# A change to a kernel

A Trainium2 kernel in raw Bass. Each change is traced through the code before it is run; then its result is given, and at the end why.

## The inputs

From the reference program:

~~~python
kernel_name = 'mk_hybrid_d1_jaxref_r8_ea57d9'
~~~

The reference program's inputs, by name, type and shape:

~~~text
L0_attn_a_x: float32 [4, 512, 128]
L0_attn_a_log_Lam_real: float32 [64]
L0_attn_a_Lam_imag: float32 [64]
L0_attn_a_B_real: float32 [64, 128]
L0_attn_a_B_imag: float32 [64, 128]
L0_attn_a_C_real: float32 [128, 64]
L0_attn_a_C_imag: float32 [128, 64]
L0_attn_a_D: float32 [128]
L0_attn_a_log_dt: float32 [1]
L0_attn_a_W_out: float32 [128, 128]
L0_attn_a_b_out: float32 [128]
L0_attn_b_Wq: float32 [128, 1024]
L0_attn_b_Wk: float32 [128, 1024]
L0_attn_b_Wv: float32 [128, 1024]
L0_attn_b_Wo: float32 [1024, 128]
L0_attn_b_rel_bias_table: float32 [32, 16]
L0_ffn_router_w: float32 [8, 128]
L0_ffn_w_gate: float32 [8, 128, 256]
L0_ffn_w_up: float32 [8, 128, 256]
L0_ffn_w_down: float32 [8, 256, 128]
~~~

## The kernel

This version passes the check below. Parts that the changes do not touch are left out, as marked.

~~~python
import math
from contextlib import ExitStack
import concourse.bass as bass
from concourse import mybir
import numpy as np
F32 = mybir.dt.float32
F32R = mybir.dt.float32r
U32 = mybir.dt.uint32
ACT = mybir.ActivationFunctionType
ALU = mybir.AluOpType
P = 128
BANK = 512
MAGIC = 1.5 * 2.0**23
GRID = 1.5 * 2.0**10
TWO_PI_1 = 6.28125
TWO_PI_2 = float(np.float32(round((2 * math.pi - TWO_PI_1) * 2**20) / 2**20))
TWO_PI_3 = float(2 * math.pi - TWO_PI_1 - TWO_PI_2)
PI_BELOW = 3.1415925
LN_EPS = 1e-5
GATE_EPS = 1e-10
NEG_START = 3.0e38
def build(nc, t, out):
    B, S, D = t["x"].shape
    N = t["lam_re"].shape[0]
    E, _, FH = t["w_gate"].shape
    NB, H = t["table"].shape
    DK = t["Wq"].shape[1] // H
    TILES = B * S // P
    QT = S // P
    CH = TILES // QT
    PAIRS = H // 2
    STEPS = H * QT
    MT = FH // P
    EW = 2 * FH + MT * D
    BAND = S + (QT - 1) * P
    assert D == P and 2 * N == P and 2 * DK == P and S == BANK and MT == 2 and CH == B
    with ExitStack() as ctx:
        def sem(name):
            return ctx.enter_context(nc.semaphore(name))
        def sb_in(stack, name, shape, dt=F32):
            return stack.enter_context(nc.sbuf_tensor(name, shape, dt))
        def sb(name, shape, dt=F32):
            return sb_in(ctx, name, shape, dt)
        bank = [ctx.enter_context(nc.psum_tensor(f"bank{i}", [P, BANK], F32)) for i in range(8)]
# ... lines 45 to 62 left out
        wvh = sb("wv_hi", [P, H * DK], F32R)
        wvl = sb("wv_lo", [P, H * DK], F32R)
# ... lines 65 to 138 left out
        bias_dram = nc.dram_tensor("bias_rows", (H, 2 * BANK), F32, kind="Internal").ap()
# ... lines 140 to 158 left out
        def ln_sems(k):
            return {n: sem(f"ln{k}_{n}") for n in ("dve", "sd", "xn", "t", "hi", "lo")}
        LN = [ln_sems(k) for k in range(4)]
        def moe_sems(k):
            names = ("lg", "rt", "ex", "ld0", "ld1", "sp", "w", "g", "u", "sg", "mul", "hi", "hl", "d", "acc", "gc")
            return {n: sem(f"moe{k}_{n}") for n in names}
        MOE = [moe_sems(k) for k in range(2)]
# ... lines 166 to 174 left out
        a_ev = sem("a_ev")
        a_pv = sem("a_pv")
        a_o = sem("a_o")
        a_xb = sem("a_xb")
        a_vp = sem("a_vp")
        a_va = sem("a_va")
        a_vd = sem("a_vd")
        a_wo = sem("a_wo")
        a_x = sem("a_x")
        s_out = sem("s_out")
        def three(pe, dst, lh, ll, rh, rl, start=True, stop=True):
            nc.tensor.matmul(dst, lh, rh, start=start, stop=False)
            nc.tensor.matmul(dst, lh, rl, start=False, stop=False)
            return nc.tensor.matmul(dst, ll, rh, start=False, stop=stop)
        def ln_vector(dve, k, ready):
            q, n_done = LN[k], [0]
            def link(ins):
                n_done[0] += 1
                ins.then_inc(q["dve"], 1)
                dve.wait_ge(q["dve"], n_done[0])
# ... lines 195 to 201 left out
            link(last)
            link(nc.vector.tensor_scalar(var[:, :], mv[:, :, 1], LN_EPS, None, ALU.add))
            dve.wait_ge(q["sd"], 1)
            link(nc.vector.reciprocal(rstd[:, :], sd[:, :]))
            link(nc.vector.tensor_tensor(newt[:, :], rstd[:, :], rstd[:, :], ALU.mult))
            link(nc.vector.tensor_tensor(newt[:, :], newt[:, :], var[:, :], ALU.mult))
            link(nc.vector.tensor_scalar(newt[:, :], newt[:, :], -0.5, 1.5, ALU.mult, ALU.add))
            link(nc.vector.tensor_tensor(rstd[:, :], rstd[:, :], newt[:, :], ALU.mult))
            for c in range(CH):
# ... lines 211 to 214 left out
            for c in range(CH):
                dve.wait_ge(q["hi"], c + 1)
                sl = slice(c * BANK, (c + 1) * BANK)
                nc.vector.tensor_tensor(xl[:, sl], bank[6 + c % 2][:, :], xh[:, sl].bitcast(F32),
                                        ALU.subtract).then_inc(q["lo"], 1)
        def ln_scalar(act, k):
            q = LN[k]
            act.wait_ge(q["dve"], 3)
            nc.scalar.activation(sd[:, :], var[:, :], ACT.Sqrt).then_inc(q["sd"], 1)
            for c in range(CH):
                act.wait_ge(q["t"], c + 1)
                nc.scalar.copy(xh[:, c * BANK:(c + 1) * BANK], bank[6 + c % 2][:, :]).then_inc(q["hi"], 1)
        def ln_tensor(pe, k):
            q = LN[k]
            for c in range(CH):
                pe.wait_ge(q["xn"], c + 1)
                if c >= 2:
                    pe.wait_ge(q["lo"], c - 1)
                for j in range(QT):
                    last = nc.tensor.transpose(bank[6 + c % 2][:, j * P:(j + 1) * P], xn[:, c * QT + j, :], ident[:, :])
                last.then_inc(q["t"], 1)
        def moe_tensor(pe, k):
            q = MOE[k]
            pe.wait_ge(LN[2 * k + 1]["lo"], CH)
            for n in range(TILES):
                tok = slice(n * P, (n + 1) * P)
                last = three(pe, bank[4][:, n * E:(n + 1) * E], xh[:, tok], xl[:, tok], rwh[:, :], rwl[:, :])
            last.then_inc(q["lg"], 1)
            def gate_up(i, j, first):
                s, par, c = 8 * i + j, j // CH, j % CH
                tok = slice(c * BANK, (c + 1) * BANK)
                if c == 0:
                    pe.wait_ge(q["w"], 2 * i + par + 1)
                for m in range(MT):
                    if not (first and j == 0):
                        pe.wait_ge(q["mul"], 2 * s - 1 + m)
                    for w, name in ((0, "g"), (1, "u")):
                        col = slice(w * FH + m * P, w * FH + (m + 1) * P)
                        three(pe, bank[2 * m + w][:, :], w_hi[:, par, col], w_lo[:, par, col], xh[:, tok],
                              xl[:, tok]).then_inc(q[name], 1)
            def down(i, j, first):
                s, jj = 8 * i + j - 1, (j - 1) % 8
                par, buf = jj // CH, jj % 2
                pe.wait_ge(q["hl"], 2 * s + 2)
                if not (first and j <= 2):
                    pe.wait_ge(q["acc"], s - 1)
                elif j == 1:
                    pe.wait_ge(q["rt"], 1)
                for n in range(QT):
                    dst = bank[4 + buf][:, n * P:(n + 1) * P]
                    for m in range(MT):
                        tok = slice(n * P, (n + 1) * P)
                        col = slice(2 * FH + m * D, 2 * FH + (m + 1) * D)
                        last = three(pe, dst, hid_hi[:, buf, m, tok], hid_lo[:, buf, m, tok], w_hi[:, par, col],
                                     w_lo[:, par, col], start=(m == 0), stop=(m == MT - 1))
                last.then_inc(q["d"], 1)
            def body(i, first):
                for j in range(8):
                    gate_up(i, j, first)
                    if not (first and j == 0):
                        down(i, j, first)
            body(0, True)
# ... lines 277 to 279 left out
        def moe_scalar(act, k):
# ... lines 281 to 283 left out
            def body(i, first):
                for j in range(8):
                    s, buf = 8 * i + j, j % 2
                    for m in range(MT):
                        act.wait_ge(q["g"], 2 * s + m + 1)
                        if not (first and j == 0):
                            act.wait_ge(q["mul"], 2 * s - 1 + m)
                        nc.scalar.activation(silu[:, m, :], bank[2 * m][:, :], ACT.Silu).then_inc(q["sg"], 1)
                    for m in range(MT):
                        act.wait_ge(q["mul"], 2 * s + m + 1)
                        if not (first and j < 2):
                            act.wait_ge(q["d"], s - 1)
                        nc.scalar.copy(hid_hi[:, buf, m, :], hid[:, m, :]).then_inc(q["hi"], 1)
            body(0, True)
            with act.Fori(1, E // 2) as i:
                body(i, False)
        def moe_vector(dve, k):
            q = MOE[k]
            n_done = [0]
            def link(ins):
                n_done[0] += 1
                ins.then_inc(q["rt"], 1)
                dve.wait_ge(q["rt"], n_done[0])
# ... lines 307 to 315 left out
            dve.wait_ge(q["ex"], 1)
            link(nc.vector.tensor_scalar(gw[:, :, :], gw[:, :, :], 1.0, None, ALU.add))
            link(nc.vector.reciprocal(gw[:, :, :], gw[:, :, :]))
            link(nc.vector.tensor_tensor(gsum[:, :, :], gw[:, :, 0:1], gw[:, :, 1:2], ALU.add))
            link(nc.vector.tensor_scalar(gsum[:, :, :], gsum[:, :, :], GATE_EPS, None, ALU.add))
            link(nc.vector.reciprocal(gsum[:, :, :], gsum[:, :, :]))
            link(nc.vector.tensor_tensor(gw[:, :, :], gw[:, :, :], gsum[:, :, :].to_broadcast([P, TILES, 2]), ALU.mult))
# ... lines 323 to 330 left out
            link(last)
            link(nc.vector.tensor_tensor(gates[:, :, :], pick[:, 0], pick[:, 1], ALU.add))
            def hidden(i, j, first):
                s, buf = 8 * i + j, j % 2
# ... lines 335 to 338 left out
                for m in range(MT):
                    dve.wait_ge(q["sg"], 2 * s + m + 1)
                    dve.wait_ge(q["u"], 2 * s + m + 1)
                    if not (first and j == 0):
                        dve.wait_ge(q["hl"], 2 * s - 1 + m)
                    nc.vector.tensor_tensor(hid[:, m, :], silu[:, m, :], bank[2 * m + 1][:, :],
                                            ALU.mult).then_inc(q["mul"], 1)
                for m in range(MT):
                    dve.wait_ge(q["hi"], 2 * s + m + 1)
                    if not (first and j < 2):
                        dve.wait_ge(q["d"], s - 1)
                    nc.vector.tensor_tensor(hid_lo[:, buf, m, :], hid[:, m, :], hid_hi[:, buf, m, :].bitcast(F32),
                                            ALU.subtract).then_inc(q["hl"], 1)
            def accumulate(i, j, first):
                s, jj = 8 * i + j - 1, (j - 1) % 8
                dve.wait_ge(q["d"], s + 1)
                dve.wait_ge(q["gc"], 2 * i + (1 if j > CH else 0) + (1 if j > 0 else 0))
                if not (first and j <= CH):
                    dve.wait_ge(q["acc"], s - 3)
                for n in range(QT):
                    tile = (jj % CH) * QT + n
                    last = nc.vector.scalar_tensor_tensor(
                        out=x[:, tile, :], in0=bank[4 + jj % 2][:, n * P:(n + 1) * P],
                        scalar=gcol[:, jj // CH, tile:tile + 1], in1=x[:, tile, :], op0=ALU.mult, op1=ALU.add)
                last.then_inc(q["acc"], 1)
            def body(i, first):
                for j in range(8):
                    hidden(i, j, first)
                    if not (first and j == 0):
                        accumulate(i, j, first)
            body(0, True)
            with dve.Fori(1, E // 2) as i:
                body(i, False)
            accumulate(E // 2, 0, False)
        def moe_sync(sp, k):
            q = MOE[k]
            def load(e, par, i, first):
                if not first:
                    sp.wait_ge(q["w"], 2 * i + par - 1)
                ld = q["ld0"] if par == 0 else q["ld1"]
                sp.dma_start(w_raw[:, par, 0:FH], t["w_gate"][e]).then_inc(ld, 16)
                sp.dma_start(w_raw[:, par, FH:2 * FH], t["w_up"][e]).then_inc(ld, 16)
                sp.dma_start(w_raw[:, par, 2 * FH:EW].rearrange("p (m d) -> p m d", m=MT),
                             t["w_down"][e].rearrange("(m p) d -> p m d", p=P)).then_inc(ld, 16)
            for par in range(2):
                load(par, par, 0, True)
            with sp.Fori(1, E // 2) as i:
                for par in range(2):
                    load(2 * i + par, par, i, False)
        def moe_pool(pool, k):
            q = MOE[k]
            def split(i, par, first):
                pool.wait_ge(q["ld0"] if par == 0 else q["ld1"], 48 * i + 48)
                if not first:
                    pool.wait_ge(q["d"], 8 * i + 4 * par - 4)
                nc.gpsimd.tensor_tensor(w_hi[:, par, :], w_raw[:, par, :], ones[:, :].to_broadcast([P, EW]),
                                        ALU.mult).then_inc(q["sp"], 1)
                pool.wait_ge(q["sp"], 2 * i + par + 1)
                nc.gpsimd.tensor_tensor(w_lo[:, par, :], w_raw[:, par, :], w_hi[:, par, :].bitcast(F32),
                                        ALU.subtract).then_inc(q["w"], 1)
            for par in range(2):
                split(0, par, True)
            with pool.Fori(1, E // 2) as i:
                for par in range(2):
                    split(i, par, False)
        def first_batch(b):
            return isinstance(b, int) and b == 0
        LAG = 3
        def at_tensor(pe):
            pe.wait_ge(LN[2]["lo"], CH)
            def head_t(b, h):
                tok = bass.ds(b * S, S)
                if not (first_batch(b) and h == 0):
                    pe.wait_ge(a_lo, b * H + h)
                three(pe, bank[4][:, :], ah[:, h, :], al[:, h, :], xh[:, tok], xl[:, tok]).then_inc(a_q, 1)
            def scores(b, s):
                h, qt, buf = s // QT, s % QT, s % 2
                tok = bass.ds(b * S, S)
                if qt == 0:
                    pe.wait_ge(a_lo, b * H + h + 1)
                if not (first_batch(b) and s < 2):
                    pe.wait_ge(a_m, b * STEPS + s - 1)
                q = slice(qt * P, (qt + 1) * P)
                three(pe, bank[buf][:, :], th[:, h % 2, q], tl[:, h % 2, q], xh[:, tok], xl[:, tok]).then_inc(a_s, 1)
            def transposes(b, s):
                pe.wait_ge(a_n, b * STEPS + s + 1)
                if not (first_batch(b) and s < 2):
                    pe.wait_ge(a_ev, b * STEPS + s - 1)
                for j in range(QT):
                    last = nc.tensor.transpose(bank[2 + s % 2][:, j * P:(j + 1) * P],
                                               prob[s % 4][:, j * P:(j + 1) * P], ident[:, :])
                last.then_inc(a_t, 1)
            def pv(b, g, kt):
                if kt == 0:
                    pe.wait_ge(a_ev, b * STEPS + 8 * g + 8)
                    pe.wait_ge(a_va, b * QT + QT)
                    pe.wait_ge(a_vd, b * QT + QT)
                    if not (first_batch(b) and g == 0):
                        pe.wait_ge(a_o, b * PAIRS + g)
                    if g == 0 and not first_batch(b):
                        pe.wait_ge(a_x, b)
                for r in range(2):
                    h = 2 * g + r
                    last = nc.tensor.matmul(bank[5][r * DK:(r + 1) * DK, :], v[:, kt, h * DK:(h + 1) * DK],
                                            probT[:, g % 2, r, kt, :], start=(kt == 0), stop=(kt == QT - 1))
                if kt == QT - 1:
                    last.then_inc(a_pv, 1)
            def values(b, kt):
                if kt == 0:
                    pe.wait_ge(a_xb, 32 * b + 32)
                for r in range(2):
                    if not (first_batch(b) and kt == 0):
                        pe.wait_ge(a_va if r == 0 else a_vd, b * QT + kt)
                    tok, col = slice(kt * P, (kt + 1) * P), slice(r * BANK, (r + 1) * BANK)
                    three(pe, bank[6 + r][:, :], xbh[:, tok], xbl[:, tok], wvh[:, col], wvl[:, col]).then_inc(a_vp, 1)
            def project(b, qt):
                if qt == 0:
                    pe.wait_ge(a_o, b * PAIRS + PAIRS)
                for g in range(PAIRS):
                    last = nc.tensor.matmul(bank[5][:, qt * P:(qt + 1) * P], oT[:, g, qt * P:(qt + 1) * P],
                                            wo[:, g, :], start=(g == 0), stop=(g == PAIRS - 1))
                if qt == QT - 1:
                    last.then_inc(a_wo, 1)
            def body(b, first):
                head_t(b, 0)
                for s in range(STEPS):
                    g, k = s // 8, s % 8
                    scores(b, s)
                    if s % QT == 1 and s + QT < STEPS:
                        head_t(b, s // QT + 1)
                    if s >= LAG:
                        transposes(b, s - LAG)
                    elif not first:
                        transposes(b - 1, STEPS + s - LAG)
                    if k >= 4:
                        if g > 0:
                            pv(b, g - 1, k - 4)
                        elif not first:
                            pv(b - 1, PAIRS - 1, k - 4)
                    if 8 <= s <= 11:
                        values(b, s - 8)
                    if 9 <= s <= 10 and not first:
                        project(b - 1, 2 * (s - 9))
                        project(b - 1, 2 * (s - 9) + 1)
            body(0, True)
            with pe.Fori(1, B) as b:
                body(b, False)
            for s in range(STEPS - LAG, STEPS):
                transposes(B - 1, s)
            for kt in range(QT):
                pv(B - 1, PAIRS - 1, kt)
            for qt in range(QT):
                project(B - 1, qt)
        def at_vector(dve):
            def low(b, h):
                dve.wait_ge(a_hi, b * H + h + 1)
                nc.vector.tensor_tensor(tl[:, h % 2, :], bank[4][:, :], th[:, h % 2, :].bitcast(F32),
                                        ALU.subtract).then_inc(a_lo, 1)
            def reciprocals(b, s):
                buf = s % 4
                nc.vector.reciprocal(inv[:, buf:buf + 1], total[:, buf:buf + 1]).then_inc(a_r, 1)
            def biased(b, s):
                h, qt, buf = s // QT, s % QT, s % 2
                top_col = BAND - 1 - (QT - 1 - qt) * P
                row_bias = bass.AP(band, h * BAND + top_col, [[H * BAND, P], [-1, S]])
                nc.vector.tensor_tensor_reduce(out=negs[buf], in0=bank[buf][:, :], in1=row_bias,
                                               scale=-1.0, scalar=NEG_START, op0=ALU.add, op1=ALU.min,
                                               accum_out=peak[:, buf:buf + 1]).then_inc(a_m, 1)
            def normalise(b, s):
                buf = s % 4
                dve.wait_ge(a_r, b * STEPS + s + 1)
                nc.vector.tensor_scalar(prob[buf], prob[buf], inv[:, buf:buf + 1], None, ALU.mult).then_inc(a_n, 1)
            def value(b, kt):
                dve.wait_ge(a_vp, b * 2 * QT + 2 * kt + 2)
                if kt == 0 and not first_batch(b):
                    dve.wait_ge(a_pv, b * PAIRS)
                nc.vector.tensor_copy(v[:, kt, BANK:2 * BANK], bank[7][:, :]).then_inc(a_vd, 1)
            def residual(b):
                dve.wait_ge(a_wo, b + 1)
                xb = x[:, bass.ds(b * QT, QT), :].rearrange("p n d -> p (n d)")
                nc.vector.tensor_tensor(xb, bank[5][:, :], xb, ALU.add).then_inc(a_x, 1)
            def body(b, first):
                low(b, 0)
                for s in range(STEPS):
                    dve.wait_ge(a_s, b * STEPS + s + 1)
                    if s >= 2 or not first:
                        dve.wait_ge(a_e, b * STEPS + s - 1)
                    behind = (b, s - 2) if s >= 2 else None if first else (b - 1, STEPS + s - 2)
                    if behind:
                        reciprocals(*behind)
                    biased(b, s)
                    if behind:
                        normalise(*behind)
                    if s % QT == 1 and s + QT < STEPS:
                        low(b, s // QT + 1)
                    if 8 <= s <= 11:
                        value(b, s - 8)
                    if s == 11 and not first:
                        residual(b - 1)
            body(0, True)
            with dve.Fori(1, B) as b:
                body(b, False)
            for s in (STEPS - 2, STEPS - 1):
                dve.wait_ge(a_e, (B - 1) * STEPS + s + 1)
                reciprocals(B - 1, s)
                normalise(B - 1, s)
            residual(B - 1)
        def at_scalar(act):
            def high(b, h):
                act.wait_ge(a_q, b * H + h + 1)
                if not (first_batch(b) and h < 2):
                    act.wait_ge(a_s, b * STEPS + QT * (h - 1))
                nc.scalar.copy(th[:, h % 2, :], bank[4][:, :]).then_inc(a_hi, 1)
            def exponentials(b, s):
                buf = s % 2
                act.wait_ge(a_m, b * STEPS + s + 1)
                if not (first_batch(b) and s < 4):
                    act.wait_ge(a_t, b * STEPS + s - 3)
                nc.scalar.activation(prob[s % 4], negs[buf], ACT.Exp, bias=peak[:, buf:buf + 1], scale=-1.0,
                                     accum_out=total[:, s % 4:s % 4 + 1]).then_inc(a_e, 1)
            def evacuate(b, s):
                g, r, qt = s // 8, (s // QT) % 2, s % QT
                act.wait_ge(a_t, b * STEPS + s + 1)
                if s % 8 == 0 and not (first_batch(b) and g < 2):
                    act.wait_ge(a_pv, b * PAIRS + g - 1)
                nc.scalar.copy(probT[:, g % 2, r, :, qt * P:(qt + 1) * P],
                               bank[2 + s % 2][:, :].rearrange("p (k q) -> p k q", k=QT)).then_inc(a_ev, 1)
            def pair_out(b, g):
                act.wait_ge(a_pv, b * PAIRS + g + 1)
                if g == 0 and not first_batch(b):
                    act.wait_ge(a_wo, b)
                nc.scalar.copy(oT[:, g, :], bank[5][:, :]).then_inc(a_o, 1)
            def value(b, kt):
                act.wait_ge(a_vp, b * 2 * QT + 2 * kt + 1)
                if kt == 0 and not first_batch(b):
                    act.wait_ge(a_pv, b * PAIRS)
                nc.scalar.copy(v[:, kt, 0:BANK], bank[6][:, :]).then_inc(a_va, 1)
            def body(b, first):
                high(b, 0)
                for s in range(STEPS):
                    g, k = s // 8, s % 8
                    if s >= LAG:
                        evacuate(b, s - LAG)
                    elif not first:
                        evacuate(b - 1, STEPS + s - LAG)
                    exponentials(b, s)
                    if s % QT == 1 and s + QT < STEPS:
                        high(b, s // QT + 1)
                    if k == 0:
                        if g > 1:
                            pair_out(b, g - 2)
                        elif not first:
                            pair_out(b - 1, PAIRS + g - 2)
                    if 8 <= s <= 11:
                        value(b, s - 8)
            body(0, True)
            with act.Fori(1, B) as b:
                body(b, False)
            for s in range(STEPS - LAG, STEPS):
                evacuate(B - 1, s)
            for g in (PAIRS - 2, PAIRS - 1):
                pair_out(B - 1, g)
        def at_sync(sp):
            def stage(b, first):
                if not first:
                    sp.wait_ge(a_vp, 2 * QT * b)
                sp.dma_start(xbh[:, :].bitcast(F32), xh[:, bass.ds(b * S, S)].bitcast(F32)).then_inc(a_xb, 16)
                sp.dma_start(xbl[:, :].bitcast(F32), xl[:, bass.ds(b * S, S)].bitcast(F32)).then_inc(a_xb, 16)
            sp.wait_ge(LN[2]["lo"], CH)
            stage(0, True)
            with sp.Fori(1, B) as b:
                stage(b, False)
        def first_buffers_free(eng):
            eng.wait_ge(m_x, CH)
            eng.wait_ge(s_pool, 11)
            eng.wait_ge(bias_out, 16)
        block = ctx.enter_context(nc.Block())
        N_SMALL = 16
        @block.sync
        def _(sp):
            xt = t["x"].rearrange("b (n p) d -> p (b n) d", p=P)
            ot = out.rearrange("b (n p) d -> p (b n) d", p=P)
            for c in range(CH):
                sp.dma_start(x[:, c * QT:(c + 1) * QT, :], xt[:, c * QT:(c + 1) * QT, :]).then_inc(x_in[c], 16)
            small = [
                (ident[:, :], t["ident"]), (iota8[:, :], t["iota8"][0:1, :].to_broadcast([P, E])),
                (times[:, :], t["times"][0:1, :].to_broadcast([P, S])),
                (b_ri[0:N, :], t["B_real"]), (b_ri[N:P, :], t["B_imag"]),
                (b_ir[0:N, :], t["B_imag"]), (b_ir[N:P, :], t["B_real"]),
                (c_ri[:, 0, :], t["C_real"]), (c_ri[:, 1, :], t["C_imag"]),
                (w_out[:, :], t["W_out"]), (dcol[:, :], t["D"].unsqueeze(1)),
                (bo[:, :], t["b_out"].unsqueeze(0).to_broadcast([P, D])),
                (ldt[:, :], t["log_dt"].unsqueeze(0).to_broadcast([P, 1])),
                (rw[:, :], t["router_w"]),
            ]
            for dst, src in small:
                sp.dma_start(dst, src).then_inc(ld_small, 16)
            for half in range(2):
                rows = slice(half * N, (half + 1) * N)
                sp.dma_start(lam[rows, 0:1], t["lam_re"].unsqueeze(1)).then_inc(ld_small, 16)
                sp.dma_start(lam[rows, 1:2], t["lam_im"].unsqueeze(1)).then_inc(ld_small, 16)
# ... lines 640 to 646 left out
            for h in range(H):
                shifted = bass.AP(bias_dram.tensor, h * 2 * BANK, [[1, P], [1, BAND]])
                sp.dma_start(band[:, h, :], shifted).then_inc(ld_band, 16)
            first_buffers_free(sp)
            moe_sync(sp, 0)
            sp.wait_ge(MOE[0]["acc"], E * CH)
            at_sync(sp)
            sp.wait_ge(a_x, B)
            moe_sync(sp, 1)
            for c in range(CH):
# ... lines 657 to 659 left out
        LD_SMALL = 16 * 18
        LD_ATTN = 16 * 6
        @block.tensor
        def _(pe):
            pe.wait_ge(ld_small, LD_SMALL)
            nc.tensor.transpose(bank[0][:, 0:P], b_ri[:, :], ident[:, :])
            nc.tensor.transpose(bank[0][:, P:2 * P], b_ir[:, :], ident[:, :])
            nc.tensor.transpose(bank[0][:, 2 * P:3 * P], w_out[:, :], ident[:, :])
            nc.tensor.transpose(bank[0][:, 3 * P:3 * P + E], rw[:, :], ident[0:E, 0:E]).then_inc(s_tp, 1)
            ln_tensor(pe, 0)
            pe.wait_ge(s_dve, 6)
            for r in range(2):
                last = nc.tensor.matmul(bank[1][:, r * D:(r + 1) * D], wcT[:, r, :], woT[:, :], start=True, stop=True)
            last.then_inc(s_tp, 1)
            pe.wait_ge(s_pool, 7)
            def ssm_in(b):
                tok = slice(b * S, (b + 1) * S)
                pe.wait_ge(LN[0]["lo"], b + 1)
                if b >= 2:
                    pe.wait_ge(m_z, 4 * (b - 1))
                for r in range(2):
                    last = three(pe, bank[2 + 2 * (b % 2) + r][:, :], bTh[:, r, :], bTl[:, r, :], xh[:, tok], xl[:, tok])
                last.then_inc(m_u, 1)
            def ssm_out(b):
                pe.wait_ge(m_zc, b + 1)
                pe.wait_ge(m_zs, b + 1)
                if b >= 2:
                    pe.wait_ge(m_x, b - 1)
                for n in range(QT):
                    dst, tok = bank[6 + b % 2][:, n * P:(n + 1) * P], slice(n * P, (n + 1) * P)
                    xtok = slice((b * QT + n) * P, (b * QT + n + 1) * P)
                    three(pe, dst, xh[:, xtok], xl[:, xtok], wdh[:, :], wdl[:, :], stop=False)
                    nc.tensor.matmul(dst, zc[:, b % 2, tok], mcs[:, 0, :], start=False, stop=False)
                    last = nc.tensor.matmul(dst, zs[:, b % 2, tok], mcs[:, 1, :], start=False, stop=True)
                last.then_inc(m_o, 1)
            ssm_in(0)
            ssm_in(1)
            pe.wait_ge(ld_attn, LD_ATTN)
            for i, (w, half) in enumerate(((wq, 0), (wq, 1), (wk, 0), (wk, 1))):
                dst = bank[i % 2]
                if i < 2:
                    pe.wait_ge(s_dve, 7)
                else:
                    pe.wait_ge(s_ev, i - 1)
                for j in range(4):
                    col = (4 * half + j) * P
                    last = nc.tensor.transpose(dst[:, j * P:(j + 1) * P], w[:, col:col + P], ident[:, :])
                last.then_inc(s_tp, 1)
            for r in range(2):
                pe.wait_ge(s_ev, 3 + r)
                nc.tensor.matmul(bank[r][0:H, :], table[:, :], oh[:, r * BANK:(r + 1) * BANK], start=True,
                                 stop=True).then_inc(s_tp, 1)
            for g in range(4):
                pe.wait_ge(s_ev, 5 + g)
                for j in range(4):
                    pair, rows = 4 * (g // 2) + j, slice((g % 2) * DK, (g % 2 + 1) * DK)
                    last = nc.tensor.matmul(bank[g % 2][:, j * P:(j + 1) * P], wqT[rows, pair, :],
                                            wkT[rows, pair, :], start=True, stop=True)
                last.then_inc(s_tp, 1)
# ... lines 719 to 729 left out
        def _(act):
# ... lines 731 to 741 left out
            for i, dst in enumerate((wqT[:, 0:4], wqT[:, 4:8], wkT[:, 0:4], wkT[:, 4:8])):
                act.wait_ge(s_tp, 3 + i)
                nc.scalar.copy(dst.rearrange("p g d -> p (g d)"), bank[i % 2][:, :]).then_inc(s_ev, 1)
            for r in range(2):
                act.wait_ge(s_tp, 7 + r)
                nc.scalar.copy(bias_row[:, r * BANK:(r + 1) * BANK], bank[r][0:H, :]).then_inc(s_ev, 1)
            for g in range(4):
                act.wait_ge(s_tp, 9 + g)
                nc.scalar.copy(af[:, 8 * (g // 2) + g % 2:8 * (g // 2) + 8:2, :],
                               bank[g % 2][:, :].rearrange("p (h d) -> p h d", h=4)).then_inc(s_ev, 1)
            ln_scalar(act, 1)
# ... lines 753 to 758 left out
        def _(pool):
            n_done = [1]
            nc.gpsimd.memset(ones[:, :], 1.0).then_inc(s_pool, 1)
            def split(hi, lo, src):
                nc.gpsimd.tensor_copy(hi, src).then_inc(s_pool, 1)
                n_done[0] += 1
                pool.wait_ge(s_pool, n_done[0])
                nc.gpsimd.tensor_tensor(lo, src, hi.bitcast(F32), ALU.subtract).then_inc(s_pool, 1)
                n_done[0] += 1
# ... lines 768 to 771 left out
            for c in range(CH):
                pool.wait_ge(LN[0]["xn"], c + 1)
                xc = x[:, c * QT:(c + 1) * QT, :]
                nc.gpsimd.tensor_tensor(xc, xc, bo[:, :].unsqueeze(1).to_broadcast([P, QT, D]),
                                        ALU.add).then_inc(s_bias, 1)
            pool.wait_ge(s_tab, 2)
            for b in range(B):
# ... lines 779 to 782 left out
            pool.wait_ge(ld_attn, LD_ATTN)
            split(wvh[:, :], wvl[:, :], wv[:, :])
            pool.wait_ge(s_ev, 10)
            split(ah[:, :, :], al[:, :, :], af[:, :, :])
            first_buffers_free(pool)
            moe_pool(pool, 0)
            pool.wait_ge(a_x, B)
            moe_pool(pool, 1)
        @block.vector
        def _(dve):
            n_done = [0]
            def link(ins):
                n_done[0] += 1
                ins.then_inc(s_dve, 1)
                dve.wait_ge(s_dve, n_done[0])
            DT, THETA, M, TURNS, REST, FINE, TMP = 0, 2, 4, 5, 6, 7, 8
            col = lambda i: cols[:, i:i + 1]
            nc.vector.memset(cols[:, 15:16], math.pi / 2)
            dve.wait_ge(s_act, 2)
            link(nc.vector.tensor_tensor(col(THETA), lam[:, 1:2], col(DT), ALU.mult))
            link(nc.vector.tensor_tensor(col(3), col(1), col(DT), ALU.mult))
            link(nc.vector.tensor_scalar(col(3), col(3), -1.0, None, ALU.mult))
            dve.wait_ge(s_tp, 1)
            nc.vector.tensor_scalar(bT[:, 0, :], bank[0][:, 0:P], col(DT), None, ALU.mult)
            nc.vector.tensor_scalar(bT[:, 1, :], bank[0][:, P:2 * P], col(DT), None, ALU.mult)
            nc.vector.tensor_copy(rwT[:, :], bank[0][:, 3 * P:3 * P + E])
            nc.vector.tensor_scalar(wd[:, :], bank[0][:, 2 * P:3 * P], dcol[:, :], None, ALU.mult)
# ... lines 810 to 817 left out
            link(nc.vector.tensor_copy(mcs[:, :, :].rearrange("p r d -> p (r d)"), bank[1][:, 0:2 * D]))
            link(nc.vector.tensor_scalar(col(TMP), col(THETA), 1 / (2 * math.pi), MAGIC, ALU.mult, ALU.add))
            link(nc.vector.tensor_scalar(col(TMP), col(TMP), -MAGIC, None, ALU.add))
            link(nc.vector.tensor_copy(col(REST), col(THETA)))
            for part in (TWO_PI_1, TWO_PI_2, TWO_PI_3):
                link(nc.vector.scalar_tensor_tensor(out=col(REST), in0=col(TMP), scalar=-part, in1=col(REST),
                                                    op0=ALU.mult, op1=ALU.add))
            link(nc.vector.tensor_scalar(col(TURNS), col(REST), 1 / (2 * math.pi), GRID, ALU.mult, ALU.add))
            link(nc.vector.tensor_scalar(col(TURNS), col(TURNS), -GRID, None, ALU.add))
            for part in (TWO_PI_1, TWO_PI_2, TWO_PI_3):
                link(nc.vector.scalar_tensor_tensor(out=col(REST), in0=col(TURNS), scalar=-part, in1=col(REST),
                                                    op0=ALU.mult, op1=ALU.add))
            link(nc.vector.tensor_scalar(col(FINE), col(REST), 1 / (2 * math.pi), None, ALU.mult))
            link(nc.vector.tensor_scalar(ang[:, :], times[:, :], col(TURNS), None, ALU.mult))
            link(nc.vector.tensor_scalar(rnd[:, :], ang[:, :], MAGIC, -MAGIC, ALU.add, ALU.add))
            link(nc.vector.tensor_tensor(ang[:, :], ang[:, :], rnd[:, :], ALU.subtract))
            link(nc.vector.scalar_tensor_tensor(out=ang[:, :], in0=times[:, :], scalar=col(FINE), in1=ang[:, :],
                                                op0=ALU.mult, op1=ALU.add))
            link(nc.vector.tensor_scalar(rnd[:, :], ang[:, :], MAGIC, -MAGIC, ALU.add, ALU.add))
# ... lines 837 to 841 left out
            for b in range(B):
# ... lines 843 to 847 left out
                dve.wait_ge(m_z, 4 * b + 2)
                nc.vector.tensor_tensor(uc[:, :], uc[:, :], us[:, :], ALU.add).then_inc(m_z, 1)
                dve.wait_ge(m_z, 4 * b + 3)
                if b >= 2:
                    dve.wait_ge(m_zc, b - 1)
                nc.vector.tensor_tensor_scan(z[:, b % 2, :], col(M).to_broadcast([P, S]), uc[:, :], 0.0, ALU.mult,
                                             ALU.add).then_inc(m_z, 1)
                dve.wait_ge(m_z, 4 * b + 4)
                if b >= 2:
                    dve.wait_ge(m_o, b - 1)
                nc.vector.tensor_tensor(zs[:, b % 2, :], z[:, b % 2, :], sinT[:, :], ALU.mult).then_inc(m_zs, 1)
                if b > 0:
# ... lines 860 to 862 left out
                    xb = x[:, ssm_residual * QT:b * QT, :].rearrange("p n d -> p (n d)")
                    nc.vector.tensor_tensor(xb, bank[6 + ssm_residual % 2][:, :], xb, ALU.add).then_inc(m_x, 1)
            dve.wait_ge(m_o, B)
            xb = x[:, (B - 1) * QT:B * QT, :].rearrange("p n d -> p (n d)")
            nc.vector.tensor_tensor(xb, bank[6 + (B - 1) % 2][:, :], xb, ALU.add).then_inc(m_x, 1)
            ln_vector(dve, 1, lambda c: dve.wait_ge(m_x, c + 1))
            first_buffers_free(dve)
# ... lines 870 to 872 left out
            at_vector(dve)
            ln_vector(dve, 3, lambda c: dve.wait_ge(a_x, c + 1))
            moe_vector(dve, 1)
_NAMES = {
# ... lines 877 to 883 left out
def bucket_onehot(seq, buckets, max_distance=128):
    d = seq - 1 - np.arange(2 * seq - 1)
    half, exact = buckets // 2, buckets // 4
    far = np.log(np.maximum(np.abs(d), 1).astype(np.float32) / np.float32(exact))
    far = far / np.float32(math.log(max_distance / exact)) * np.float32(half - exact)
    far = np.minimum(exact + far.astype(np.int32), half - 1)
    bucket = (d > 0) * half + np.where(np.abs(d) < exact, np.abs(d), far)
    hot = np.zeros((buckets, 2 * seq), np.float32)
    hot[bucket, np.arange(2 * seq - 1)] = 1.0
    return hot
def kernel(**inputs):
# ... lines 895 to 904 left out
    for short, a in arrays.items():
        feeds[f"in_{short}"] = a
        aps[short] = nc.dram_tensor(f"in_{short}", a.shape, mybir.dt.from_np(a.dtype), kind="ExternalInput").ap()
    out = nc.dram_tensor("out_0", arrays["x"].shape, F32, kind="ExternalOutput").ap()
# ... lines 909 to 912 left out
~~~

## The check

Each version is built for the chip and then run in the instruction-level simulator with its race detector on. The run must end, and the outputs must be finite and agree with the reference within bounds. A version can fail by a data race, a semaphore race, a deadlock, NaN or inf, wrong values, a read of memory that it has not written, or a refusal by the build. The simulator fills memory that was never written with NaN and refuses most reads of bytes that still belong to an earlier tile.

## Change 1, to the kernel above

~~~diff
--- before.py
+++ after.py
@@ -404,6 +404,7 @@
         def first_batch(b):
             return isinstance(b, int) and b == 0
         LAG = 3
+        PV_LAG = 8 + LAG
         def at_tensor(pe):
             pe.wait_ge(LN[2]["lo"], CH)
             def head_t(b, h):
@@ -428,41 +429,46 @@
                     last = nc.tensor.transpose(bank[2 + s % 2][:, j * P:(j + 1) * P],
                                                prob[s % 4][:, j * P:(j + 1) * P], ident[:, :])
                 last.then_inc(a_t, 1)
-            def pv(b, g, kt):
-                if kt == 0:
+            def pv(b, g, i):
+                half, kt = i // QT, i % QT
+                if i == 0:
                     pe.wait_ge(a_ev, b * STEPS + 8 * g + 8)
-                    pe.wait_ge(a_va, b * QT + QT)
-                    pe.wait_ge(a_vd, b * QT + QT)
-                    if not (first_batch(b) and g == 0):
-                        pe.wait_ge(a_o, b * PAIRS + g)
-                    if g == 0 and not first_batch(b):
-                        pe.wait_ge(a_x, b)
+                    if not (first_batch(b) and g < 2):
+                        pe.wait_ge(a_o, b * PAIRS + g - 1)
+                if g == 0 and half == 0:
+                    pe.wait_ge(a_va, b * QT + kt + 1)
+                    pe.wait_ge(a_vd, b * QT + kt + 1)
+                if g == 1 and i == 0 and not first_batch(b):
+                    pe.wait_ge(a_x, b)
+                q = slice(half * 2 * P, (half + 1) * 2 * P)
                 for r in range(2):
                     h = 2 * g + r
-                    last = nc.tensor.matmul(bank[5][r * DK:(r + 1) * DK, :], v[:, kt, h * DK:(h + 1) * DK],
-                                            probT[:, g % 2, r, kt, :], start=(kt == 0), stop=(kt == QT - 1))
-                if kt == QT - 1:
-                    last.then_inc(a_pv, 1)
-            def values(b, kt):
-                if kt == 0:
+                    last = nc.tensor.matmul(bank[5 + 2 * (g % 2)][r * DK:(r + 1) * DK, q],
+                                            v[:, kt, h * DK:(h + 1) * DK], probT[:, g % 2, r, kt, q],
+                                            start=(kt == 0), stop=(kt == QT - 1))
+                last.then_inc(a_pv, 1)
+            def values(b, kt, r):
+                if kt == 0 and r == 0:
                     pe.wait_ge(a_xb, 32 * b + 32)
-                for r in range(2):
-                    if not (first_batch(b) and kt == 0):
-                        pe.wait_ge(a_va if r == 0 else a_vd, b * QT + kt)
-                    tok, col = slice(kt * P, (kt + 1) * P), slice(r * BANK, (r + 1) * BANK)
-                    three(pe, bank[6 + r][:, :], xbh[:, tok], xbl[:, tok], wvh[:, col], wvl[:, col]).then_inc(a_vp, 1)
+                if r == 1:
+                    pe.wait_ge(a_va, b * QT + kt + 1)
+                elif not (first_batch(b) and kt == 0):
+                    pe.wait_ge(a_vd, b * QT + kt)
+                tok, col = slice(kt * P, (kt + 1) * P), slice(r * BANK, (r + 1) * BANK)
+                three(pe, bank[6][:, :], xbh[:, tok], xbl[:, tok], wvh[:, col], wvl[:, col]).then_inc(a_vp, 1)
             def project(b, qt):
                 if qt == 0:
                     pe.wait_ge(a_o, b * PAIRS + PAIRS)
                 for g in range(PAIRS):
-                    last = nc.tensor.matmul(bank[5][:, qt * P:(qt + 1) * P], oT[:, g, qt * P:(qt + 1) * P],
+                    last = nc.tensor.matmul(bank[7][:, qt * P:(qt + 1) * P], oT[:, g, qt * P:(qt + 1) * P],
                                             wo[:, g, :], start=(g == 0), stop=(g == PAIRS - 1))
                 if qt == QT - 1:
                     last.then_inc(a_wo, 1)
             def body(b, first):
                 head_t(b, 0)
                 for s in range(STEPS):
-                    g, k = s // 8, s % 8
+                    if 7 <= s <= 10:
+                        values(b, s - 7, 0)
                     scores(b, s)
                     if s % QT == 1 and s + QT < STEPS:
                         head_t(b, s // QT + 1)
@@ -470,23 +476,22 @@
                         transposes(b, s - LAG)
                     elif not first:
                         transposes(b - 1, STEPS + s - LAG)
-                    if k >= 4:
-                        if g > 0:
-                            pv(b, g - 1, k - 4)
-                        elif not first:
-                            pv(b - 1, PAIRS - 1, k - 4)
-                    if 8 <= s <= 11:
-                        values(b, s - 8)
-                    if 9 <= s <= 10 and not first:
-                        project(b - 1, 2 * (s - 9))
-                        project(b - 1, 2 * (s - 9) + 1)
+                    g, i = (s - PV_LAG) // 8, (s - PV_LAG) % 8
+                    if g >= 0:
+                        pv(b, g, i)
+                    elif not first:
+                        pv(b - 1, PAIRS + g, i)
+                    if 7 <= s <= 10:
+                        values(b, s - 7, 1)
+                    if 12 <= s <= 15 and not first:
+                        project(b - 1, s - 12)
             body(0, True)
             with pe.Fori(1, B) as b:
                 body(b, False)
             for s in range(STEPS - LAG, STEPS):
                 transposes(B - 1, s)
-            for kt in range(QT):
-                pv(B - 1, PAIRS - 1, kt)
+            for s in range(STEPS, STEPS + PV_LAG):
+                pv(B - 1, (s - PV_LAG) // 8, (s - PV_LAG) % 8)
             for qt in range(QT):
                 project(B - 1, qt)
         def at_vector(dve):
@@ -510,13 +515,13 @@
                 nc.vector.tensor_scalar(prob[buf], prob[buf], inv[:, buf:buf + 1], None, ALU.mult).then_inc(a_n, 1)
             def value(b, kt):
                 dve.wait_ge(a_vp, b * 2 * QT + 2 * kt + 2)
-                if kt == 0 and not first_batch(b):
-                    dve.wait_ge(a_pv, b * PAIRS)
-                nc.vector.tensor_copy(v[:, kt, BANK:2 * BANK], bank[7][:, :]).then_inc(a_vd, 1)
+                if not first_batch(b):
+                    dve.wait_ge(a_pv, b * STEPS - 3 + kt)
+                nc.vector.tensor_copy(v[:, kt, BANK:2 * BANK], bank[6][:, :]).then_inc(a_vd, 1)
             def residual(b):
                 dve.wait_ge(a_wo, b + 1)
                 xb = x[:, bass.ds(b * QT, QT), :].rearrange("p n d -> p (n d)")
-                nc.vector.tensor_tensor(xb, bank[5][:, :], xb, ALU.add).then_inc(a_x, 1)
+                nc.vector.tensor_tensor(xb, bank[7][:, :], xb, ALU.add).then_inc(a_x, 1)
             def body(b, first):
                 low(b, 0)
                 for s in range(STEPS):
@@ -531,9 +536,9 @@
                         normalise(*behind)
                     if s % QT == 1 and s + QT < STEPS:
                         low(b, s // QT + 1)
-                    if 8 <= s <= 11:
-                        value(b, s - 8)
-                    if s == 11 and not first:
+                    if 7 <= s <= 10:
+                        value(b, s - 7)
+                    if s == 16 and not first:
                         residual(b - 1)
             body(0, True)
             with dve.Fori(1, B) as b:
@@ -559,19 +564,19 @@
             def evacuate(b, s):
                 g, r, qt = s // 8, (s // QT) % 2, s % QT
                 act.wait_ge(a_t, b * STEPS + s + 1)
-                if s % 8 == 0 and not (first_batch(b) and g < 2):
-                    act.wait_ge(a_pv, b * PAIRS + g - 1)
+                if s % 8 in (0, 2) and not (first_batch(b) and g < 2):
+                    act.wait_ge(a_pv, b * STEPS + 8 * (g - 2) + (8 if s % 8 else 4))
                 nc.scalar.copy(probT[:, g % 2, r, :, qt * P:(qt + 1) * P],
                                bank[2 + s % 2][:, :].rearrange("p (k q) -> p k q", k=QT)).then_inc(a_ev, 1)
             def pair_out(b, g):
-                act.wait_ge(a_pv, b * PAIRS + g + 1)
+                act.wait_ge(a_pv, b * STEPS + 8 * g + 8)
                 if g == 0 and not first_batch(b):
                     act.wait_ge(a_wo, b)
-                nc.scalar.copy(oT[:, g, :], bank[5][:, :]).then_inc(a_o, 1)
+                nc.scalar.copy(oT[:, g, :], bank[5 + 2 * (g % 2)][:, :]).then_inc(a_o, 1)
             def value(b, kt):
                 act.wait_ge(a_vp, b * 2 * QT + 2 * kt + 1)
-                if kt == 0 and not first_batch(b):
-                    act.wait_ge(a_pv, b * PAIRS)
+                if not first_batch(b):
+                    act.wait_ge(a_pv, b * STEPS - 3 + kt)
                 nc.scalar.copy(v[:, kt, 0:BANK], bank[6][:, :]).then_inc(a_va, 1)
             def body(b, first):
                 high(b, 0)
@@ -584,13 +589,13 @@
                     exponentials(b, s)
                     if s % QT == 1 and s + QT < STEPS:
                         high(b, s // QT + 1)
-                    if k == 0:
+                    if k == LAG:
                         if g > 1:
                             pair_out(b, g - 2)
                         elif not first:
                             pair_out(b - 1, PAIRS + g - 2)
-                    if 8 <= s <= 11:
-                        value(b, s - 8)
+                    if 7 <= s <= 10:
+                        value(b, s - 7)
             body(0, True)
             with act.Fori(1, B) as b:
                 body(b, False)
~~~

### Trace

1. The diff, hunk by hunk.
 - `PV_LAG = 8 + LAG` = 11.
 - `pv(b, g, i)`: eight calls per pair, two 256-column halves, bank 5 or 7, and one a_pv increment per call.
 - `values(b, kt, r)`: bank 6 only, with r=0 and r=1 at different points of a step.
 - `project`: bank 7, steps 12..15.
 - PE `body` and tail: new schedule.
 - DVE `value`: bank 6, steps 7..10, wait on a_pv. `residual`: bank 7, step 16.
 - ACT `evacuate`: two waits per pair. `pair_out`: k == 3, bank 5 or 7, a_pv scaled by 8. `value`: steps 7..10.

2. Sizes. wq is split into two halves of four P-wide columns, so H*DK = 1024, H = 16, PAIRS = 8, QT = 4, STEPS = 64. Then 8*PAIRS = STEPS, so a_pv rises by 64 per batch. Does the loop give 64 calls in order? Step 11 gives (0,0), step 18 (0,7), step 19 (1,0) and step 63 (52//8, 52%8) = (6,4). In the next batch, step 0 gives -11//8 = -2 and i = 5, so pv(b-1,6,5); step 3 gives pv(b-1,7,0); step 10 gives (7,7). The tail s=64..74 gives (6,5)..(7,7). After PE step s of batch b, a_pv = 64b + s - 10. Nothing is missing or doubled.

3. Does splitting the bank into halves break accumulation? i=0..3 is half 0, kt 0..3, ended by `stop=(kt == QT - 1)`. i=4..7 is half 1, and its `start` clears bits over the bank and the quadrants written. The Trainium skill's PSUM page says that start clears bits, not data, over the whole 2 KiB bank on those quadrants. Half 0 is complete by then and takes no more additions, so its sums stay. r=0 writes partitions 0..63 and r=1 writes 64..127: different quadrants. Operands: output 64 x 256 fp32 (1 KiB of a bank), moving `probT[:, g % 2, r, kt, q]` 256 columns. Legal.

4. Banks 5 and 7 against their readers. pv(b,g,0) waits `a_o, b * PAIRS + g - 1`. For g=2 that is 8b+1, so pair_out(b,0) has read bank 5. For g=0, b>=1 it is 8b-1, so pair_out(b-1,6) is done. For g=7 it is pair_out 0..5, the last reader of bank 7 among pairs. For g=1 it is 8b, plus `pe.wait_ge(a_x, b)`. Only bank 7 also holds the projection, and g=1 is its first pair user afterwards. The move of the a_x wait from g=0 to g=1 fits.

5. `project` writes bank 7 at steps 12..15. Could pair 7 of b-1 still be there? pv(b-1,7,7) is at step 10; `pe.wait_ge(a_o, b * PAIRS + PAIRS)` with argument b-1 requires pair_out(b-1,7), which runs at ACT step 11. The residual waits a_wo, then reads bank 7 at DVE step 16. PE's next write there is at step 19 behind a_x. Clean. In batch 0 the bank 7 contents of LN 2 are released by `pe.wait_ge(LN[2]["lo"], CH)`.

6. Bank 6 carries both value halves. kt=0 of batch 0: PE writes r=0 (a_vp 1); ACT waits a_vp 1, copies, a_va 1. PE r=1 waits a_va 1, writes, a_vp 2. DVE waits 2, copies, a_vd 1. kt=1 r=0 waits a_vd 1. At batch 1, r=0 waits a_vd 4. ACT and DVE never read the bank together, nor does PE write during either read. ACT's copy uses `v[:, kt, 0:BANK]` and DVE's `BANK:2 * BANK`, matching r.

7. Does `value` overwrite v too early? pv(b-1,7,i) leaves a_pv at 64b - 7 + i. The last read of v[:,kt] is i = 4+kt, count 64b - 3 + kt, exactly the wait `a_pv, b * STEPS - 3 + kt`. kt=0 gives 64b-3; kt=3 gives 64b. Both readers' columns are covered since the increment follows r=1. The Trainium skill's TensorE page states that matmuls complete in program order, so one increment stands for both.

8. Does pv read v before it is written? For g=0, half 0 it waits a_va and a_vd at 4b+kt+1 for each kt. Half 1 and later pairs follow on the same queue. Closed.

9. probT overwriting. evacuate(b,16) writes probT slot 0, qt 0 and waits a_pv >= 64b+4: half 0 of pair 0, both heads, done. qt 1 lies in that half. evacuate(b,18), s%8 = 2, waits 64b+8 before qt 2. The r=1 part (s%8 4..7) follows. For g=0 of batch b the counts are 64b-12 and 64b-8, pair 6 of b-1; for g=1 they are 64b-4 and 64b. Right. pv's read is behind `a_ev, b * STEPS + 8 * g + 8`, the entire pair.

10. Deadlock around step 7, b>=1. PE: values r=0, scores(7), transposes(4), pv(b-1,7,4), then r=1 waiting for a_va. ACT: evacuate(4), exponentials(7), value 0, which needs a_vp from r=0 and a_pv 64b-3 = 64b+7-10, from the pv just before r=1. So the wait is met. exponentials(7) needs DVE biased(7), which needs scores(7) and a_e from step 5. DVE value then needs r=1. Next, PE step 8 needs a_vd from DVE step 7. No cycle. Step 9 adds head_t(3), needing low(b,2) from DVE step 5, and high(b,3) before ACT value, needing that head_t. It precedes r=1 on PE. Also met.

11. Deadlock elsewhere. PE step 3: pv(b-1,7,0) needs evacuate(b-1,63), ACT step 2. PE step 11: needs evacuate(7), ACT step 10, and pair_out(b-1,6), ACT step 3. PE step 12: pair_out(b-1,7), ACT step 11, behind exponentials(11), whose scores came before. DVE step 16 needs PE step 15. PE step 19 needs DVE step 16. ACT pair_out(b,0), step 19, needs a_pv 64b+8 from PE step 18, and a_wo b from step 15. ACT step 21 evacuate(18) needs 64b+8, PE step 18. ACT step 11 evacuate(8) needs 64b-4, PE step 6. All point backwards.

12. Tail. pv(B-1,7,0) needs evacuate(63) in ACT's tail, and a_o 8(B-1)+6, whose pair_out(5) was at ACT step 59. pair_out 6 and 7 wait 64(B-1)+56 and +64. project waits for both. The last residual reads bank 7 before a_x B. LN 3's bank 7 transposes depend on xn, whose statistics cover all chunks by `ready` waits on a_x; part of ln_vector is left out, but DVE issues that residual and `last` links precede xn. Bank 6's last readers were waited on by pv. MoE's bank 5 is behind a_o.

13. oT: pair_out(b,0) waits `a_wo, b`, so projection b-1 has finished reading. xbh/xbl: SP waits 8b of a_vp, still two increments per kt. Residual writes x, which no attention instruction otherwise touches. a_pv has one incrementing engine, so no semaphore race. No allocation changes; k is dropped in PE's body and not used there.

14. Weighing. No fault was found. The riskiest new access is the reuse of v by `value(b, kt)` during half 1 of the previous batch's last pair, closed by `a_pv, b * STEPS - 3 + kt`; next is bank 7 shared by odd pairs and projection, closed by the a_o and a_x waits. Residual doubt lies in buffers whose allocation is left out. The forecast is a pass.

Verdict before the run: it passes the check (chance of passing: 93 in 100).

### Result

The version passed the check.

## Why change 1 passed

A near version deadlocked:

~~~text
DeadlockException: Deadlock detected!
simulate(): machine quiescent with 27 timeline(s) still parked — deadlock:
  core 0 I-2254: parked on SemWait { wait: SyncWait { sync_type: semaphore, id: 192, ant_name: Some("a_va"), wait_mode: sem_ge_reg, wait_value: None, wait_reg: Some("PE_tmp_2251") }, receive_overhead_ns: 29 }
  core 0 I-4954: parked on SemWait { wait: SyncWait { sync_type: semaphore, id: 188, ant_name: Some("a_pv"), wait_mode: sem_ge_reg, wait_value: None, wait_reg: Some("Activation_tmp_4865") }, receive_overhead_ns: 8 }
[cut]
~~~

From that version to this one:

~~~diff
--- before.py
+++ after.py
@@ -477,6 +477,4 @@
                     elif not first:
                         transposes(b - 1, STEPS + s - LAG)
-                    if 7 <= s <= 10:
-                        values(b, s - 7, 1)
                     g, i = (s - PV_LAG) // 8, (s - PV_LAG) % 8
                     if g >= 0:
@@ -484,4 +482,6 @@
                     elif not first:
                         pv(b - 1, PAIRS + g, i)
+                    if 7 <= s <= 10:
+                        values(b, s - 7, 1)
                     if 12 <= s <= 15 and not first:
                         project(b - 1, s - 12)
~~~

The easiest place to break is PE step 7 of a batch after the first, where V of batch b overwrites V still read by the last pair of b-1. ACT's `value` waits `a_pv, b * STEPS - 3 + kt`, which is 64b-3 for kt=0. After PE step s, a_pv stands at 64b+s-10, so 64b-3 is reached only by `pv(b - 1, PAIRS + g, i)` of step 7 itself. PE's `values(b, s - 7, 1)` waits `pe.wait_ge(a_va, b * QT + kt + 1)`, which ACT raises after its copy. This version issues the pv first, then that `values`, so ACT can proceed. Steps 8, 9 and 10 pair with 64b-2, 64b-1 and 64b in the same way.

The near version put `values(b, s - 7, 1)` ahead of the pv. a_pv then stood at 64b-4 while PE waited for a_va and ACT waited for 64b-3. The message shows both ends: one wait on `a_va` with register `PE_tmp_2251`, and one on `a_pv` with register `Activation_tmp_4865`. Register-valued waits fit the `Fori` body. The message prints no wait values, so kt=0 of batch 1 as the first stop is likely. The rule comes from the code: each queue is in order, and the increment must be issued before the wait that depends on it.

The trace in hindsight. The forecast was right. Step 10 decided it: it puts `pv(b-1,7,4)` before the r=1 wait and recounts 64b-3 = 64b+7-10, the very order the near version reversed. Steps 2 and 7 supply the counts and stand on recount. Step 12 rested partly on the left-out lines of `ln_vector`, for how LN 3 follows the last residual. The pass settles, for the simulator, the doubts about that tail and about buffers whose allocation is not printed. It settles nothing about a run on the chip (not run).

To carry over. When an overwrite's wait is tightened to a per-step count and two engines hand one PSUM bank back and forth, compute the count at the exact point in the step. Check that the instruction supplying it is issued ahead of any wait that depends on the overwrite.
